# A change to a kernel

A Trainium2 kernel in raw Bass. Each change is traced through the code before it is run; then its result is given, and at the end why.

## The inputs

From the reference program:

~~~python
kernel_name = 'mk_cond_resid_d2_seqx_r2_710a6b'
~~~

The reference program's inputs, by name, type and shape:

~~~text
x: float32 [8, 512, 512]
cond_1024: float32 [8, 512]
mask_Bx1x1xS_ff0: float32 [8, 1, 1, 512]
L0_cond_c_attn_w: float32 [512, 1536]
L0_cond_c_attn_b: float32 [1536]
L0_cond_c_proj_w: float32 [512, 512]
L0_cond_c_proj_b: float32 [512]
L0_cond_uk_w: float32 [512, 512]
L0_cond_uk_b: float32 [512]
L0_cond_uv_w: float32 [512, 512]
L0_cond_uv_b: float32 [512]
L1_cond_Wx: float32 [512, 512]
L1_cond_Wh: float32 [512, 512]
L1_cond_b: float32 [512]
~~~

## The kernel

This version passes the check below. Parts that the changes do not touch are left out, as marked.

~~~python
from contextlib import ExitStack
import concourse.bass as bass
from concourse import mybir
P = 128
Q = 32
B = 8
S = 512
D = 512
H = 16
DH = D // H
C = D // P
HC = H // C
BLOCKS = S // P
PAIRS = B // 2
W = P // 2
PARTS = S // W
QUADS = 2
PAIRED = 2
TRIPS = PARTS * QUADS
UNITS = 2 * H
HEADS = TRIPS * UNITS
GROUPS = HEADS // HC
STEPS = W // QUADS
HALF = STEPS // 2
OUTS = S // HALF
SCALE = DH ** -0.5
ROOT = DH ** 0.5
BANK = 512
GROUP = 4
FIRST = S - W
PROBS = 5
TURNED = 6
ROOM = 3 * 2 * S
LOADS = 5
SPLIT_AT = (16, 16, 15, 15, 15, 15, 15, 15)
CHUNK_AT = (18, 18, 16, 16, 16, 16, 16, 16)
VTILES = 2
TURN_LAG = 2
PV_LAG = 8
F32 = mybir.dt.float32
F32R = mybir.dt.float32r
ALU = mybir.AluOpType
ACT = mybir.ActivationFunctionType
AX = mybir.AxisListType
WEIGHT_LOADS = 16 * 2
SETUP_LOADS = 16 * 9
SPLITS = (0, 2, 4, 6, 1, 3, 5, 7)
LAGS = {
    "DVE": {"xsplit": 0.7, "k": 0.2, "v": 0.2, "imgscore": 0.2, "score": 0.2, "turn": 0.2, "imgprob": 0.0,
            "total": 0.5, "norm": 0.2, "attnlow": 0.9, "proj": 0.2, "step": 0.1, "hist": 0.8,
            "vimg": 0.2, "wproj": 0.8},
    "ACT": {"xsplit": 0.0, "q": 0.2, "score": 0.8, "turn": 0.2, "imgprob": 0.2, "imgturn": 0.2,
            "rowturn": 0.2, "norm": 0.6, "step": 0.5, "out": 0.2, "wproj": 0.0},
    "POOL": {"mskload": 0.9, "mskscale": 1.0, "vstore": 1.0, "out": 1.0, "k": 0.7, "vimg": 1.6},
    "SP": {"xload": 0.8, "vimgload": 0.9, "k": 0.7, "kqload": 0.8, "vload": 0.5},
}
DENSE_KINDS = ("vfirst", "q", "k", "v", "imgscore", "imgturn", "rowturn", "proj", "out")
def block_of(g):
    return g // QUADS
def keys(g):
    return W * (block_of(g) + 1)
def tiles_of(g):
    return -(-keys(g) // P)
def tile_places():
    places, at = [], 0
    for group in range(GROUPS):
        size = 2 * keys(group // 8)
        if at + size > ROOM:
            at = 0
        over = [m + 1 for m, (_, begin, width) in enumerate(places) if at < begin + width and begin < at + size]
        places.append((max(over + [group - LOADS + 1, 0]), at, size))
        at += size
    return places
PLACES = tile_places()
def v_loads():
    counts = []
    for group in range(GROUPS):
        n = keys(group // 8)
        mine = 2 * (n // P > 0) + 2 * (n % P > 0)
        counts.append(mine + (counts[group - VTILES] if group >= VTILES else 0))
    return counts
V_LOADS = v_loads()
def main_order():
    out, seen, loads = [], set(), [("kqload", group, 0, 0.0) for group in range(GROUPS) if not PLACES[group][0]]
    loads += [("vload", group, 0, 0.0) for group in range(VTILES)]
    def emit(events):
        for event in events:
            out.append(event)
            seen.add(event[:3])
            for load in list(loads):
                trip, k = divmod(load[1], 8)
                if (("k", trip, k % C) if load[0] == "kqload" else ("vstore", trip, k // C)) in seen:
                    out.append(load)
                    loads.remove(load)
    def chunk(g, c):
        return [("q", g, c, 1.5), ("k", g, c, 1.5), ("imgscore", g, c, 0.5)]
    def values(g, e):
        return [("vfirst", g, e, 1.45), ("v", g, e, 1.45), ("vstore", g, e, 0.0)]
    def begin(g):
        return [("xsplit", g, k, 0.0) for k in range(2)]
    def finish(g):
        return ([("proj", g, c, 1.5) for c in range(C)] + [("xload", g + 2, 0, 0.0)] * (g + 2 < TRIPS)
                + [("finished", g, 0, 0.0)])
    emit([("mskload", 0, 0, 0.0), ("mskload", 0, 1, 0.0), ("mskscale", 0, 0, 0.0), ("mskscale", 0, 1, 0.0)]
         + chunk(0, 0) + [("vimg", 0, 0, 3.7)] + chunk(0, 1) + chunk(0, 2) + [("xload", 1, 0, 0.0)])
    side, until = [], 0
    for u in range(HEADS + 2 * H):
        g, h = divmod(u, UNITS)
        block, h2 = divmod(u, H)
        if h == 0 and g < TRIPS:
            side, until = (chunk(g, 3) + values(g, 0) if g == 0 else []) + values(g, 1), 9 if g else 5
        if g == 0 and h in (5, 6, 7, 8):
            emit([("wproj", 0, h - 5, 0.0)])
        if u == 9:
            emit([("vimgload", 0, 0, 0.0)])
        if h == 10 and 0 < g <= TRIPS:
            side, until = finish(g - 1), 12
        if g + 1 < TRIPS and h == SPLIT_AT[block_of(g)]:
            emit(begin(g + 1))
        if g + 1 < TRIPS and h == CHUNK_AT[block_of(g)]:
            side += chunk(g + 1, 0) + chunk(g + 1, 1) + chunk(g + 1, 2) + values(g + 1, 0) + chunk(g + 1, 3)
            until = UNITS - 1
        if h2 == 8 and 0 < block <= 2 * TRIPS:
            emit([("norm", block - 1, 0, 0.9)])
            if block < 2 * TRIPS:
                emit([("vimgload", block // 2, block % 2, 0.0)])
        if h2 == 9 and 0 < block <= 2 * TRIPS:
            emit([("attnlow", block - 1, 0, 0.0)])
            if block + 1 < 2 * TRIPS:
                emit([("mskscale", (block + 1) // 2, (block + 1) % 2, 0.0)])
        if u >= PV_LAG and (u - PV_LAG) % HC == 0 and u - PV_LAG < HEADS:
            v = (u - PV_LAG) // HC
            if v + VTILES < GROUPS:
                loads.append(("vload", v + VTILES, 0, 0.0))
            emit([("pv", v, 0, 0.1 + 0.213 * keys(v // 8) / P)])
        if TURN_LAG <= u < HEADS + TURN_LAG:
            v = u - TURN_LAG
            emit([("turn", v, 0, 0.05 + 0.11 * tiles_of(v // UNITS))])
        if u < HEADS:
            if u % HC == 0:
                emit([("score", v, 0, 0.06 + 0.06 * keys(g) / P) for v in range(u, u + HC)])
            if u % HC == HC - 1:
                loads += [("kqload", group, 0, 0.0) for group in range(GROUPS) if PLACES[group][0] == u // HC + 1]
            if h2 == 15 and block + 2 < 2 * TRIPS:
                emit([("mskload", (block + 2) // 2, block % 2, 0.0)])
        if 0 < block <= 2 * TRIPS:
            emit({1: [("imgprob", block - 1, 0, 0.0)], 2: [("total", block - 1, 0, 0.0)],
                  4: [("imgturn", block - 1, 0, 0.15)], 5: [("rowturn", block - 1, 0, 0.5)]}.get(h2, []))
        share = sum(w for *_, w in side) / max(until + 1 - h, 1)
        while side and (g >= TRIPS or h >= until or side[0][3] == 0.0 or share > side[0][3] / 2):
            share -= side[0][3]
            emit([side.pop(0)])
            if out[-1][0] == "vfirst":
                share -= side[0][3]
                emit([side.pop(0)])
    return out
def order():
    main = main_order()
    begins = {g: n for n, (kind, g, i, _) in enumerate(main) if (kind, i) == ("proj", 0)}
    ends = {g: n for n, (kind, g, i, _) in enumerate(main) if kind == "finished"}
    place = {}
    first, last = ends[QUADS - 1] + 1, begins[TRIPS - 1]
    whole = sum(w for *_, w in main[first:last])
    done, t = 0.0, 0
    for at in range(first, last):
        done += main[at][3]
        if main[at][0] == "score" and main[at][1] % HC < HC - 1:
            continue
        while (t < FIRST and at > ends[(t // W + 1) * QUADS - 1]
               and (done >= whole * (t + 0.5) / FIRST or at + 1 == last)):
            place.setdefault(at, []).append(t)
            t += 1
    plan = {name: [] for name in ("PE", "DVE", "ACT", "POOL", "SP")}
    clock = 0.0
    def put(kind, g, i, w):
        nonlocal clock
        plan["PE"].append((len(plan["PE"]), kind, g, i))
        clock += w
        for name, lags in LAGS.items():
            if kind == "k" and name == ("POOL" if g == 0 else "SP"):
                continue
            if kind in lags or (name, kind, g) == ("ACT", "xsteps", 0):
                plan[name].append((clock + lags.get(kind, 0.0), kind, g, i))
    def step(t):
        if t % GROUP == 0 and t < FIRST:
            put("xsteps", t // GROUP, 0, 0.9)
        put("step", t, 0, 1.05)
        if t % GROUP == GROUP - 1:
            put("hist", t // GROUP, 0, 0.0)
        if t >= FIRST and t // GROUP + 1 < S // GROUP:
            put("xpart", t // GROUP + 1, t % GROUP, 0.2)
        if t % HALF == 2 and t > HALF:
            put("out", t // HALF - 1, 0, 0.5)
    for at, (kind, g, i, w) in enumerate(main):
        put(kind, g, i, w)
        for t in place.get(at, []):
            step(t)
    for c in range(C):
        put("xpart", FIRST // GROUP, c, 0.2)
    for t in range(FIRST, S):
        step(t)
        clock += 0.7
    put("out", OUTS - 1, 0, 0.5)
    return {name: [event[1:] for event in sorted(plan[name], key=lambda event: event[0])] for name in plan}
def attention_recurrence(nc, x, cond, mask, w_qkv, b_qk, b_v, w_proj, b_proj, uk_w, uk_b, uv_w, uv_b,
                         w_x, w_h, b_h, ident_in, causal_in, headmask_in, out):
    ORDER = order()
    JOB, DONE, uses, turn, held = {}, {}, [0, 0, 0], 0, None
    for kind, g, i in ORDER["PE"]:
        if kind in DENSE_KINDS + ("turn",) and kind != "v":
            count = 2 if ("xsteps", 0, 0) in JOB else 3
            n = turn % count
            if n == held:
                turn += 1
                n = turn % count
            JOB["v" if kind == "vfirst" else kind, g, i] = n, uses[n]
            uses[n] += 1
            turn += 1
        if kind == "vfirst":
            held = n
        elif kind in DENSE_KINDS:
            held = None if kind == "v" else held
            DONE[kind, g, i] = len(DONE) + 1
        elif (kind, g) == ("xsteps", 0):
            JOB[kind, g, i] = 2, uses[2]
    with ExitStack() as ctx:
        def sb(name, shape, dt=F32):
            return ctx.enter_context(nc.sbuf_tensor(name, shape, dt))
        def sem(name):
            return ctx.enter_context(nc.semaphore(name))
        wqkv_hi = sb("wqkv_hi", [P, C, 3 * D], F32R)
        wqkv_lo = sb("wqkv_lo", [P, C, 3 * D], F32R)
        wproj_hi = sb("wproj_hi", [P, C, D], F32R)
        wproj_lo = sb("wproj_lo", [P, C, D], F32R)
        wx = sb("wx", [P, C, D])
        wh = sb("wh", [P, C, D])
        bqk = sb("bqk", [P, 2, C])
        bv = sb("bv", [P, D])
        bproj = sb("bproj", [P, C])
        bx = sb("bx", [P, C])
        ukb = sb("ukb", [P, C])
        ident = sb("ident", [P, P])
        causal = sb("causal", [P, W])
        xin = sb("xin", [P, 2, PAIRED, C, P])
        xT_hi = sb("xT_hi", [P, C, 2 * P], F32R)
        xT_lo = sb("xT_lo", [P, C, 2 * P], F32R)
        q = sb("q", [P, 2, C, 2 * P])
        knew = sb("knew", [P, C, 2 * P])
        k_tiles = sb("kt", [P, ROOM])
        vbuf = sb("vbuf", [P, 2 * D + VTILES * 2 * BLOCKS * P])
        msk = sb("msk", [P, 2, S])
        kimg = sb("kimg", [P, C, B, HC])
        bxrows = sb("bxrows", [P, P])
        vimg = sb("vimg", [2 * H, D])
        probs = sb("probs", [P, PROBS, S])
        probsT = sb("probsT", [P, TURNED, S])
        nmax = sb("nmax", [P, 2, H])
        nimg = sb("nimg", [P, 2, 2, H])
        rowsum = sb("rowsum", [P, 2, H])
        dimg = sb("dimg", [P, 2, H])
        pimg = sb("pimg", [P, 2, 2 * H])
        total = sb("total", [P, 2, H])
        rinv = sb("rinv", [P, 2, H])
        pimgT = sb("pimgT", [2 * H, P])
        attnT_hi = sb("attnT_hi", [P, C, 2 * P], F32R)
        attnT_lo = sb("attnT_lo", [P, C, 2 * P], F32R)
        x1T = sb("x1T", [P, C, 2 * P])
        spread = sb("spread", [P, 2, D])
        x1 = sb("x1", [P, C, 2, B * W])
        pre = sb("pre", [P, C, Q])
        states = sb("states", [P, 4 * (P + 1) + 4])
        hist = sb("hist", [P, 2, C, B, HALF])
        outs = sb("outs", [P, D])
        imgT = sb("imgT", [P, C, B])
        dense = [ctx.enter_context(nc.psum_tensor(f"dense{i}", [P, BANK], F32)) for i in range(2)]
        scores = [ctx.enter_context(nc.psum_tensor(f"scores{i}", [P, BANK], F32)) for i in range(HC)]
        pv = ctx.enter_context(nc.psum_tensor("pv", [P, BANK], F32))
        rec = ctx.enter_context(nc.psum_tensor("rec", [P, BANK], F32))
        banks = dense + [rec]
        vnew = vbuf[:, 0:2 * D].rearrange("p (e d) -> p e d", e=2)
        vtile = [vbuf[:, 2 * D + 2 * n * BLOCKS * P:2 * D + 2 * (n + 1) * BLOCKS * P]
                 .rearrange("p (b n d) -> p b n d", b=2, d=P) for n in range(VTILES)]
        rinvx = spread[:, 0, :].rearrange("p (h q) -> p h q", h=H)
        rbc = spread[:, 1, :].rearrange("p (c q) -> p c q", c=C)
        spare = probsT[:].rearrange("p a n -> p (a n)")
# ... lines 286 to 304 left out
        k_dram = nc.dram_tensor("k_dram", [B, C, P, S], F32, kind="Internal").ap()
        v_dram = nc.dram_tensor("v_dram", [B, S, D], F32, kind="Internal").ap()
        vimg_dram = nc.dram_tensor("vimg_dram", [B, H, D], F32, kind="Internal").ap()
# ... lines 308 to 336 left out
        shifted_ready = sem("shifted_ready")
        probs_ready = sem("probs_ready")
        turned_ready = sem("turned_ready")
# ... lines 340 to 360 left out
        def folded(ap):
            return ap.rearrange("p (j f c) -> p f j c", j=C, f=C)
        def bank(kind, g, i):
            return banks[JOB[kind, g, i][0]]
        def copied(kind, g, i):
            return dense_copied[JOB[kind, g, i][0]]
        def wait_bank(eng, kind, g, i):
            n, before = JOB[kind, g, i]
            if before:
                eng.wait_ge(dense_copied[n], before)
        def wait_dense(eng, kind, g, i):
            eng.wait_ge(dense_ready, DONE[kind, g, i])
        def wait_copied(eng, kind, g, i):
            n, before = JOB[kind, g, i]
            eng.wait_ge(dense_copied[n], before + 1)
        def turns_copied(group):
            return dict((JOB["turn", g, 0][0], JOB["turn", g, 0][1] + 1) for g in range(HC * group, HC * group + HC))
        def heads_tile(group):
            _, at, size = PLACES[group]
            return k_tiles[:, at:at + size].rearrange("p (b n) -> p b n", b=2)
        def rec_bank(k):
            return scores[0] if k >= FIRST // GROUP and k % 2 == 0 else rec
        def state_tile(t):
            s = t % GROUP
            at = P * s if s < GROUP - 1 else P * s + GROUP
            return states[:, at:at + P].rearrange("p (f q) -> p f q", f=C)
        def state_cells(t):
            return state_tile(t).rearrange("p f (b z) -> p f b z", z=GROUP)[:, :, :, (t + 1) % GROUP]
        def x1_cells(g, f, n):
            p, r = divmod(g, QUADS)
            return x1[:, f, p % 2, :].rearrange("p (m b s) -> p b m s", b=B, s=GROUP)[:, 4 * r + n]
        def x1_group(k):
            b, m = divmod(k, W // GROUP)
            return x1[:, :, b % 2, B * GROUP * m:B * GROUP * (m + 1)]
        def split_product(out, hi, lo, moving_hi, moving_lo, first, last):
            pe = nc.tensor
            pe.matmul(out, hi, moving_hi, start=first, stop=False)
            pe.matmul(out, hi, moving_lo, start=False, stop=False)
            return pe.matmul(out, lo, moving_hi, start=False, stop=last)
        def store_keys(eng, g, i, stored):
            p, r = divmod(g, QUADS)
            eng.dma_start(k_dram[4 * r:4 * r + 4, i, :, W * p:W * p + W].rearrange("b p t -> p b t"),
                          knew[:, i, :].rearrange("p (b t) -> p b t", b=4)).then_inc(stored, 16)
        def wait_stored(eng, g, i):
            if g:
                eng.wait_ge(k_stored[i], 16 * g)
            else:
                eng.wait_ge(k_stored_first[i], 16)
        def halves(e):
            return [(slice(None), slice(C // 2 * k, C // 2 * (k + 1)), slice(P * e, P * e + P)) for k in range(2)]
        def load_x(eng, g):
            p, r = divmod(g, QUADS)
            for k in range(2):
                for pair in range(PAIRED):
                    eng.dma_start(xin[:, g % 2, pair, 2 * k:2 * k + 2, :].rearrange("p f (e t) -> p (f e) t", e=2),
                                  x[p // 2 * PAIRS + 2 * r + pair, :, 2 * k:2 * k + 2, :]
                                  .rearrange("p f (e t) -> p (f e) t", e=2)[:, :, W * (p % 2):W * (p % 2) + W]
                                  ).then_inc(x_loaded[g % 2][k], 16)
        def x_halves(g, k):
            return xin[:, g % 2, :, 2 * k:2 * k + 2, :].rearrange("p b f t -> p f b t")
        def in_pairs(ap):
            return ap.rearrange("p f (b t) -> p f b t", b=PAIRED)
        block = ctx.enter_context(nc.Block())
        @block.sync
        def _(sp):
# ... lines 426 to 435 left out
            for kind, g, i in ORDER["SP"]:
# ... lines 437 to 442 left out
                elif kind == "vimgload":
                    if (g, i) == (0, 0):
                        sp.wait_ge(vimg_stored, 16)
                    else:
                        sp.wait_ge(attn_summed, 2 * g + i)
                    sp.dma_start(vimg[:], vimg_dram[4 * r + 2 * i:4 * r + 2 * i + 2].rearrange("b h d -> (b h) d")
# ... lines 449 to 452 left out
                elif kind == "kqload":
                    trip, k = divmod(g, 8)
                    p, r = divmod(trip, QUADS)
                    e, c = divmod(k, C)
                    wait_stored(sp, trip, c)
                    if PLACES[g][0]:
                        sp.wait_ge(scores_ready, HC * PLACES[g][0])
                    sp.dma_start(heads_tile(g), k_dram[4 * r + 2 * e:4 * r + 2 * e + 2, c, :, 0:keys(trip)]
                                 .rearrange("b p t -> p b t")).then_inc(tile_loaded[g % LOADS], 16)
                elif kind == "vload":
                    trip, k = divmod(g, 8)
                    p, r = divmod(trip, QUADS)
                    e, c = divmod(k, C)
                    sp.wait_ge(v_stored[e], 32 * (trip + 1))
                    if g >= VTILES:
                        sp.wait_ge(pv_done, g - VTILES + 1)
                    whole, left = divmod(keys(trip), P)
                    for b in range(2):
                        mine = v_dram[4 * r + 2 * e + b, 0:keys(trip), P * c:P * c + P]
                        if whole:
                            sp.dma_start(vtile[g % VTILES][:, b, 0:whole, :],
                                         mine[0:P * whole].rearrange("(n q) d -> q n d", q=P)
                                         ).then_inc(v_loaded[g % VTILES], 16)
                        if left:
                            sp.dma_start(vtile[g % VTILES][0:left, b, whole, :], mine[P * whole:P * whole + left]
                                         ).then_inc(v_loaded[g % VTILES], 16)
        @block.gpsimd
        def _(pool):
            for tile, a in ((ukb[:], uk_b), (bqk[:], b_qk), (causal[0:W, :], causal_in[0:W, 0:W]), (causal[W:P, :], causal_in[W:P, W:P]),
                            (bproj[:], b_proj), (bx[:], b_h),
                            (uvb, uv_b.rearrange("(a n) -> a n", a=1).broadcast_to([P, D])), (headmask, headmask_in),
                            (bv[:], b_v.rearrange("(a n) -> a n", a=1).broadcast_to([P, D]))):
                pool.dma_start(tile, a).then_inc(setup_loaded, 16)
            pool.wait_ge(setup_loaded, SETUP_LOADS)
            for kind, g, i in ORDER["POOL"]:
                p, r = divmod(g, QUADS)
                if kind == "mskload":
                    if g == 0:
                        pool.wait_ge(low_ready, C)
                    else:
                        pool.wait_ge(shifted_ready, UNITS * (g - 1) + H * (i + 1))
                    for b in range(2):
                        pool.dma_start(msk[W * b:W * b + W, i, 0:keys(g)],
                                       mask[4 * r + 2 * i + b, 0, 0:1, 0:keys(g)].broadcast_to([W, keys(g)])
                                       ).then_inc(msk_loaded[i], 16)
                elif kind == "vimg":
                    pool.wait_ge(image_ready, 2)
                    pool.dma_start(vimg_dram.rearrange("b h d -> (b h) d"), vimg_heads).then_inc(vimg_stored, 16)
                    for tile, w in ((wx, w_x), (wh, w_h)):
                        pool.dma_start(tile[:], w).then_inc(weights_loaded, 16)
                elif kind == "mskscale":
                    pool.wait_ge(msk_loaded[i], 32 * (g + 1))
                    pool.tensor_scalar(msk[:, i, 0:keys(g)], msk[:, i, 0:keys(g)], ROOT, None,
                                       ALU.mult).then_inc(mask_scaled, 1)
                    pool.wait_ge(mask_scaled, 2 * g + i + 1)
                    pool.tensor_tensor(msk[:, i, W * p:W * (p + 1)], msk[:, i, W * p:W * (p + 1)],
                                       causal[:], ALU.add).then_inc(mask_ready, 1)
                elif kind == "k":
                    wait_copied(pool, kind, g, i)
                    store_keys(pool, g, i, k_stored[i])
                elif kind == "vstore":
                    wait_copied(pool, "v", g, i)
                    for b in range(2):
                        pool.dma_start(v_dram[4 * r + 2 * i + b, W * p:W * p + W, :], vnew[W * b:W * b + W, i, :]
                                       ).then_inc(v_stored[i], 16)
                elif kind == "out":
                    wait_copied(pool, "out", g, 0)
                    pool.dma_start(out[:, g * HALF:(g + 1) * HALF, :], outs[:]).then_inc(out_stored, 16)
            pool.wait_ge(out_stored, 16 * OUTS)
            for e in range(2):
                pool.wait_ge(v_stored[e], 32 * TRIPS)
            pool.wait_ge(vimg_stored, 16)
        @block.scalar
        def _(act):
            def high_qkv(i):
                f, half = divmod(i, 2)
                act.wait_ge(qkv_loaded[i], 16)
                act.copy(wqkv_hi[:, f, W2 * half:W2 * (half + 1)], raw_qkv[i]).then_inc(high_ready, 1)
            for i in SPLITS[0:C]:
                high_qkv(i)
            for k in range(2):
                act.wait_ge(x_loaded[0][k], 32)
                act.copy(in_pairs(xT_hi[:, 2 * k:2 * k + 2, :]), x_halves(0, k)).then_inc(xT_high, 1)
            for i in SPLITS[C:2 * C]:
                high_qkv(i)
            for f, d in enumerate(scores):
                act.wait_ge(setup_turned, C + 2 + f)
                act.copy(wh[:, f, :], d[:, :]).then_inc(values_copied, 1)
            act.wait_ge(setup_loaded, SETUP_LOADS)
            def set_bias(k):
                if k == FIRST // GROUP:
                    act.wait_ge(shifted_ready, HEADS)
                act.copy(rec_bank(k)[:, 0:P], bxrows[:]).then_inc(bias_set, 1)
            for kind, g, i in ORDER["ACT"]:
                if kind == "xsplit":
                    act.wait_ge(x_loaded[g % 2][i], 32 * (g // 2 + 1))
                    wait_dense(act, "v", g - 1, 1)
                    act.copy(in_pairs(xT_hi[:, 2 * i:2 * i + 2, :]), x_halves(g, i)).then_inc(xT_high, 1)
                elif kind == "q":
                    wait_dense(act, kind, g, i)
                    act.activation(q[:, g % 2, i, :], bank(kind, g, i)[:, 0:2 * P], ACT.Identity,
                                   bias=bqk[:, 0, i:i + 1]).then_inc(copied(kind, g, i), 1)
                elif kind == "score":
                    trip, u = divmod(g, UNITS)
                    n = keys(trip)
                    e, h = divmod(u, H)
                    act.wait_ge(shifted_ready, g + 1)
                    act.activation(probs[:, g % PROBS, 0:n], probs[:, g % PROBS, 0:n], ACT.Exp, scale=-1.0,
                                   bias=nmax[:, e, h:h + 1], accum_out=rowsum[:, e, h:h + 1]).then_inc(probs_ready, 1)
                elif kind == "turn" and g % 2:
                    n = P * tiles_of(g // UNITS)
                    rows = slice(0, min(P, keys(g // UNITS)))
                    act.wait_ge(turned_ready, g + 1)
                    if g >= TURNED:
                        act.wait_ge(pv_done, (g - TURNED) // HC + 1)
                    act.copy(probsT[rows, g % TURNED, 0:n], bank(kind, g, 0)[rows, 0:n]).then_inc(copied(kind, g, 0), 1)
                elif kind == "wproj":
                    act.wait_ge(proj_loaded, 16 * C)
                    act.copy(wproj_hi[:, i, :], raw_proj[i]).then_inc(high_ready, 1)
                elif kind == "imgprob":
                    e = g % 2
                    act.wait_ge(dimg_ready, g + 1)
                    for b in range(2):
                        act.activation(pimg[W * b:W * b + W, e, H * b:H * b + H], dimg[W * b:W * b + W, e, :], ACT.Exp
                                       ).then_inc(pimg_ready, 1)
                elif kind == "imgturn":
                    wait_dense(act, kind, g, 0)
                    if g:
                        act.wait_ge(attn_summed, g)
                    act.copy(pimgT[:], bank(kind, g, 0)[0:2 * H, 0:P]).then_inc(copied(kind, g, 0), 1)
                elif kind == "rowturn":
                    wait_dense(act, kind, g, 0)
                    act.copy(spread[:, 1, :], bank(kind, g, 0)[:, :]).then_inc(copied(kind, g, 0), 1)
                elif kind == "norm":
                    for k, mine in enumerate(halves(g % 2)):
                        act.wait_ge(attn_ready, 2 * g + k + 1)
                        act.copy(attnT_hi[mine], x1T[mine]).then_inc(attn_high, 1)
                elif kind == "xsteps":
                    act.wait_ge(bank_marked, 1)
                    act.wait_ge(bx_turned, 1)
                    set_bias(0)
                elif kind == "out":
                    wait_dense(act, kind, g, 0)
                    if g:
                        act.wait_ge(out_stored, 16 * g)
                    act.copy(folded(outs[:]), bank(kind, g, 0)[:, :].rearrange("p (f j c) -> p f j c", f=C, j=C)
                             ).then_inc(copied(kind, g, 0), 1)
                elif kind == "step":
                    k, s = divmod(g, GROUP)
                    act.wait_ge(pre_ready, g + 1)
                    if s == GROUP - 1 and g < FIRST:
                        set_bias(k + 1)
                    if s == 0 and k:
                        act.wait_ge(hist_kept, k)
                    act.activation(state_cells(g), pre[:].rearrange("p f (b z) -> p f b z", z=GROUP)[:, :, :, s],
                                   ACT.Tanh).then_inc(h_ready, 1)
                    if s == GROUP - 1 and FIRST - 1 <= g < S - 1 - GROUP:
                        set_bias(k + 2)
        @block.vector
        def _(dve):
            def low_qkv(n):
                f, half = divmod(SPLITS[n], 2)
                part = slice(W2 * half, W2 * (half + 1))
                dve.wait_ge(high_ready, n + 1)
                dve.tensor_tensor(wqkv_lo[:, f, part], raw_qkv[SPLITS[n]], wqkv_hi[:, f, part].bitcast(F32), ALU.subtract
                                  ).then_inc(low_ready, 1)
            dve.memset(states[:], 0.0).then_inc(zeroed, 1)
            dve.memset(kimg[:], 0.0).then_inc(zeroed, 1)
            dve.memset(pimg[:], 0.0).then_inc(zeroed, 1)
            dve.wait_ge(zeroed, 3)
            dve.wait_ge(setup_turned, 1)
            dve.tensor_copy(imgT[:], pv[:, 0:C * B].rearrange("p (f b) -> p f b", f=C)).then_inc(setup_copied, 1)
            dve.tensor_copy(state_cells(-1), pv[:, 0:C * B].rearrange("p (f b) -> p f b", f=C)).then_inc(h_ready, 1)
            for f, d in enumerate(scores):
                dve.wait_ge(setup_turned, 2 + f)
                dve.tensor_copy(wx[:, f, :], d[:, :]).then_inc(setup_copied, 1)
            dve.wait_ge(setup_copied, 1)
            dve.tensor_copy(imgTx, imgT[:].unsqueeze(3).broadcast_to([P, C, B, H])).then_inc(setup_copied, 1)
            for n in range(C):
                low_qkv(n)
            for k in range(2):
                half = slice(2 * k, 2 * k + 2)
                dve.wait_ge(xT_high, k + 1)
                dve.tensor_tensor(in_pairs(xT_lo[:, half, :]), x_halves(0, k), in_pairs(xT_hi[:, half, :].bitcast(F32)),
                                  ALU.subtract).then_inc(xT_low, 1)
            dve.wait_ge(setup_loaded, SETUP_LOADS)
            dve.wait_ge(setup_product, 1)
            for j in range(HC):
                rows = slice(Q * j, Q * j + Q)
                dve.tensor_tensor(kimg[rows, :, :, j], rec[rows, 0:C * B].rearrange("p (c b) -> p c b", c=C),
                                  ukb[rows, :].unsqueeze(2).broadcast_to([Q, C, B]), ALU.add).then_inc(kimg_ready, 1)
            dve.wait_ge(kimg_ready, HC)
            dve.tensor_scalar(kimg[:], kimg[:], -SCALE, None, ALU.mult).then_inc(kimg_ready, 1)
            for n in range(C, 2 * C):
                low_qkv(n)
            for kind, g, i in ORDER["DVE"]:
                if kind == "xsplit":
                    half = slice(2 * i, 2 * i + 2)
                    dve.wait_ge(xT_high, 2 * g + i + 1)
                    dve.tensor_tensor(in_pairs(xT_lo[:, half, :]), x_halves(g, i), in_pairs(xT_hi[:, half, :].bitcast(F32)),
                                      ALU.subtract).then_inc(xT_low, 1)
                elif kind == "vimg":
                    dve.wait_ge(setup_product, 2)
                    dve.tensor_tensor(vimg_all, scores[0][:, :], uvb, ALU.add).then_inc(image_ready, 1)
                    dve.wait_ge(image_ready, 1)
                    dve.tensor_tensor(vimg_heads, vimg_all, headmask, ALU.mult).then_inc(image_ready, 1)
                elif kind == "wproj":
                    dve.wait_ge(high_ready, 2 * C + i + 1)
                    dve.tensor_tensor(wproj_lo[:, i, :], raw_proj[i], wproj_hi[:, i, :].bitcast(F32), ALU.subtract
                                      ).then_inc(low_ready, 1)
                    if i == C - 1:
                        dve.tensor_copy(pre[:], bx[:].unsqueeze(2).broadcast_to([P, C, Q])).then_inc(bx_spread, 1)
                        dve.wait_ge(bx_spread, 1)
                        dve.transpose(bxrows[:], pre_all).then_inc(bx_turned, 1)
                elif kind == "k":
                    wait_dense(dve, kind, g, i)
                    if g:
                        wait_stored(dve, g - 1, i)
                    dve.tensor_scalar(knew[:, i, :], bank(kind, g, i)[:, 0:2 * P], bqk[:, 1, i:i + 1], None,
                                      ALU.add).then_inc(copied(kind, g, i), 1)
                elif kind == "v":
                    wait_dense(dve, kind, g, i)
                    if g:
                        dve.wait_ge(v_stored[i], 32 * g)
                    dve.tensor_tensor(vnew[:, i, :], bank(kind, g, i)[:, :], bv[:], ALU.add
                                      ).then_inc(copied(kind, g, i), 1)
                elif kind == "imgscore":
                    wait_dense(dve, kind, g, i)
                    dve.tensor_copy(nimg[:, g % 2, :, HC * i:HC * i + HC],
                                    bank(kind, g, i)[:, 0:2 * HC].rearrange("p (e j) -> p e j", e=2)
                                    ).then_inc(copied(kind, g, i), 1)
                elif kind == "score":
                    trip, u = divmod(g, UNITS)
                    n = keys(trip)
                    e, h = divmod(u, H)
                    dve.wait_ge(scores_ready, g + 1)
                    if g >= PROBS:
                        dve.wait_ge(turned_ready, g - PROBS + 1)
                    if h == 0:
                        dve.wait_ge(mask_ready, 2 * trip + e + 1)
                    if h % HC == 0:
                        wait_copied(dve, "imgscore", trip, h // HC)
                    dve.tensor_tensor_reduce(out=probs[:, g % PROBS, 0:n], in0=scores[g % HC][:, 0:n],
                                             in1=msk[:, e, 0:n], scale=-SCALE, scalar=nimg[:, trip % 2, e, h:h + 1],
                                             op0=ALU.add, op1=ALU.min, accum_out=nmax[:, e, h:h + 1]
                                             ).then_inc(shifted_ready, 1)
                elif kind == "turn" and g % 2 == 0:
                    n = P * tiles_of(g // UNITS)
                    rows = slice(0, min(P, keys(g // UNITS)))
                    dve.wait_ge(turned_ready, g + 1)
                    if g >= TURNED:
                        dve.wait_ge(pv_done, (g - TURNED) // HC + 1)
                    dve.tensor_copy(probsT[rows, g % TURNED, 0:n], bank(kind, g, 0)[rows, 0:n]).then_inc(copied(kind, g, 0), 1)
                elif kind == "imgprob":
                    e = g % 2
                    dve.wait_ge(shifted_ready, H * (g + 1))
                    dve.tensor_tensor(dimg[:, e, :], nmax[:, e, :], nimg[:, g // 2 % 2, e, :], ALU.subtract).then_inc(dimg_ready, 1)
                elif kind == "total":
                    e = g % 2
                    dve.wait_ge(pimg_ready, 2 * g + 2)
                    dve.wait_ge(probs_ready, H * (g + 1))
                    for b in range(2):
                        mine = slice(W * b, W * b + W)
                        dve.tensor_tensor(total[mine, e, :], rowsum[mine, e, :], pimg[mine, e, H * b:H * b + H], ALU.add
                                          ).then_inc(total_ready, 1)
                    dve.wait_ge(total_ready, 2 * g + 2)
                    dve.reciprocal(rinv[:, e, :], total[:, e, :]).then_inc(recip_ready, 1)
                    dve.wait_ge(recip_ready, g + 1)
                    if g == 0:
                        dve.wait_ge(vimg_stored, 16)
                    dve.tensor_copy(rinvx, rinv[:, e, :].unsqueeze(2).broadcast_to([P, H, Q])).then_inc(rinv_ready, 1)
                elif kind == "norm":
                    dve.wait_ge(attn_summed, g + 1)
                    wait_copied(dve, "rowturn", g, 0)
                    for mine in halves(g % 2):
                        chunks = mine[1]
                        dve.tensor_tensor(x1T[mine], pv[:, :].rearrange("p (c q) -> p c q", c=C)[:, chunks, :],
                                          rbc[:, chunks, :], ALU.mult).then_inc(attn_ready, 1)
                elif kind == "attnlow":
                    for k, mine in enumerate(halves(g % 2)):
                        dve.wait_ge(attn_high, 2 * g + k + 1)
                        dve.tensor_tensor(attnT_lo[mine], x1T[mine], attnT_hi[mine].bitcast(F32),
                                          ALU.subtract).then_inc(attn_split, 1)
                elif kind == "proj":
                    wait_dense(dve, kind, g, i)
                    if i == 0 and g >= 2 * QUADS:
                        dve.wait_ge(hist_kept, W // GROUP * (g // QUADS - 1))
                    for b in range(4):
                        cells, mine = slice(W * b, W * b + W), slice(W * (b % 2), W * (b % 2) + W)
                        last = dve.scalar_tensor_tensor(
                            out=x1_cells(g, i, b), in0=bank(kind, g, i)[:, cells].rearrange("p (m s) -> p m s", s=GROUP),
                            scalar=bproj[:, i:i + 1],
                            in1=xin[:, g % 2, b // 2, i, mine].rearrange("p (m s) -> p m s", s=GROUP),
                            op0=ALU.add, op1=ALU.add)
                    last.then_inc(copied(kind, g, i), 1)
                elif kind == "step":
                    dve.wait_ge(rec_ready, g + 1)
                    dve.transpose(pre_all, rec_bank(g // GROUP)[:, 0:P]).then_inc(pre_ready, 1)
                elif kind == "hist":
                    dve.wait_ge(h_ready, GROUP * (g + 1) + 1)
                    o, at = divmod(GROUP * g, HALF)
                    if at == 0 and o > 1:
                        wait_dense(dve, "out", o - 2, 0)
                    dve.tensor_tensor(hist[:, o % 2, :, :, at:at + GROUP], diagonal,
                                      x1_group(g).rearrange("p f (b s) -> p f b s", s=GROUP), ALU.add
                                      ).then_inc(hist_kept, 1)
        @block.tensor
        def _(pe):
            pe.wait_ge(key_loaded, 48)
            for f in range(C):
                last = pe.transpose(pv[:, B * f:B * f + B], cond_sb[:, P * f:P * f + P], ident[0:B, 0:B])
            last.then_inc(setup_turned, 1)
            for f, d in enumerate(scores):
                for o in range(C):
                    last = pe.transpose(d[:, P * o:P * o + P], uk_raw[:, o, P * f:P * f + P], ident[:])
                last.then_inc(setup_turned, 1)
            pe.wait_ge(setup_copied, 1 + C)
            for c in range(C):
                for f in range(C):
                    last = pe.matmul(rec[:, B * c:B * c + B], wx[:, f, P * c:P * c + P], imgT[:, f, :],
                                     start=f == 0, stop=f == C - 1)
            last.then_inc(setup_product, 1)
            pe.wait_ge(value_loaded, 16)
            for f, d in enumerate(scores):
                for o in range(C):
                    last = pe.transpose(d[:, P * o:P * o + P], uv_raw[:, o, P * f:P * f + P], ident[:])
                last.then_inc(setup_turned, 1)
            for kind, g, i in ORDER["PE"]:
                if kind == "vfirst":
                    wait_bank(pe, "v", g, i)
                elif kind in DENSE_KINDS:
                    if kind != "v":
                        wait_bank(pe, kind, g, i)
                    d = bank(kind, g, i)
# ... lines 787 to 798 left out
                elif kind in ("vfirst", "v"):
                    mine = slice(P * i, P * i + P)
                    for f in range(C // 2) if kind == "vfirst" else range(C // 2, C):
                        last = split_product(bank("v", g, i)[:, :], xT_hi[:, f, mine], xT_lo[:, f, mine],
                                             wqkv_hi[:, f, 2 * D:3 * D], wqkv_lo[:, f, 2 * D:3 * D],
# ... lines 804 to 806 left out
                elif kind == "vimg":
# ... lines 808 to 811 left out
                    last.then_inc(setup_product, 1)
                elif kind == "imgscore":
                    if (g, i) == (0, 0):
                        pe.wait_ge(kimg_ready, HC + 1)
# ... lines 816 to 822 left out
                    last.then_inc(dense_ready, 1)
                elif kind == "score":
                    trip, u = divmod(g, UNITS)
                    n = keys(trip)
# ... lines 827 to 841 left out
                    last.then_inc(scores_ready, 1)
                elif kind == "turn":
                    n = keys(g // UNITS)
                    pe.wait_ge(probs_ready, g + 1)
                    wait_bank(pe, kind, g, 0)
                    for at in range(0, n, P):
                        last = pe.transpose(bank(kind, g, 0)[0:min(P, n - at), at:at + P],
                                            probs[:, g % PROBS, at:min(at + P, n)], ident[:])
                    last.then_inc(turned_ready, 1)
                elif kind == "pv":
# ... lines 852 to 867 left out
                    last.then_inc(pv_done, 1)
                elif kind == "imgturn":
                    pe.wait_ge(pimg_ready, 2 * g + 2)
                    pe.transpose(d[0:2 * H, 0:P], pimg[:, g % 2, :], ident[:]).then_inc(dense_ready, 1)
# ... lines 872 to 877 left out
                elif kind == "norm":
                    wait_copied(pe, "imgturn", g, 0)
                    pe.wait_ge(vimg_loaded, 16 * (g + 1))
                    for c in range(C):
# ... lines 882 to 894 left out
                elif kind in ("xsteps", "xpart"):
# ... lines 896 to 903 left out
                    pe.wait_ge(bias_set, g + 1)
                    for f in range(C) if kind == "xsteps" else (i,):
                        for j in range(C):
                            pe.matmul(rec_bank(g)[Q * j:Q * j + Q, 0:P], x1_group(g)[:, f],
# ... lines 908 to 925 left out
def kernel(x, cond_1024, mask_Bx1x1xS_ff0, L0_cond_c_attn_w, L0_cond_c_attn_b, L0_cond_c_proj_w,
# ... lines 927 to 938 left out
    def folded(a, axis):
        axis %= a.ndim
        cut = a.reshape(a.shape[:axis] + (C, C, Q) + a.shape[axis + 1:])
        return np.swapaxes(cut, axis, axis + 1).reshape(a.shape)
    def chunked(a):
        return np.swapaxes(a.reshape((C, P) + a.shape[1:]), 0, 1)
# ... lines 945 to 960 left out
    aps = {name: nc.dram_tensor(name, a.shape, mybir.dt.from_np(a.dtype), kind="ExternalInput").ap()
           for name, a in arrays.items()}
    out = nc.dram_tensor("out", (B, S, D), F32, kind="ExternalOutput").ap()
# ... lines 964 to 966 left out
~~~

## The check

Each version is built for the chip and then run in the instruction-level simulator with its race detector on. The run must end, and the outputs must be finite and agree with the reference within bounds. A version can fail by a data race, a semaphore race, a deadlock, NaN or inf, wrong values, a read of memory that it has not written, or a refusal by the build. The simulator fills memory that was never written with NaN and refuses most reads of bytes that still belong to an earlier tile.

## Change 1, to the kernel above

~~~diff
--- before.py
+++ after.py
@@ -28,15 +28,15 @@
 BANK = 512
 GROUP = 4
 FIRST = S - W
-PROBS = 5
+PROBS = 7
 TURNED = 6
-ROOM = 3 * 2 * S
+ROOM = 2 * 2 * S
 LOADS = 5
 SPLIT_AT = (16, 16, 15, 15, 15, 15, 15, 15)
 CHUNK_AT = (18, 18, 16, 16, 16, 16, 16, 16)
 VTILES = 2
-TURN_LAG = 2
-PV_LAG = 8
+TURN_LAG = 4
+PV_LAG = 10
 F32 = mybir.dt.float32
 F32R = mybir.dt.float32r
 ALU = mybir.AluOpType
@@ -54,6 +54,7 @@
     "POOL": {"mskload": 0.9, "mskscale": 1.0, "vstore": 1.0, "out": 1.0, "k": 0.7, "vimg": 1.6},
     "SP": {"xload": 0.8, "vimgload": 0.9, "k": 0.7, "kqload": 0.8, "vload": 0.5},
 }
+NEXT = {"DVE": 0.7, "ACT": 0.9}
 DENSE_KINDS = ("vfirst", "q", "k", "v", "imgscore", "imgturn", "rowturn", "proj", "out")
 def block_of(g):
     return g // QUADS
@@ -180,7 +181,8 @@
             if kind == "k" and name == ("POOL" if g == 0 else "SP"):
                 continue
             if kind in lags or (name, kind, g) == ("ACT", "xsteps", 0):
-                plan[name].append((clock + lags.get(kind, 0.0), kind, g, i))
+                behind = g % HC * NEXT.get(name, 0.0) if kind == "score" else 0.0
+                plan[name].append((clock + lags.get(kind, 0.0) + behind, kind, g, i))
     def step(t):
         if t % GROUP == 0 and t < FIRST:
             put("xsteps", t // GROUP, 0, 0.9)
~~~

### Trace

1. Hunks in order.
 - `PROBS` 5→7: ring of `probs`, its index `g % PROBS`, and the DVE wait `g - PROBS + 1`.
 - `ROOM` 3072→2048: `k_tiles` and `PLACES`, hence the waits and emission points of `kqload`.
 - `TURN_LAG` 2→4 and `PV_LAG` 8→10: positions of `turn` and `pv` in the PE order, and of `vload`.
 - New `NEXT`: DVE 0.7, ACT 0.9.
 - `put`: adds `g % HC * NEXT` to the sort key of `score` on DVE and ACT. This reorders those two queues; PE order is untouched by it.

2. Space. `probs` gains 2·512·4 = 4096 bytes per partition and `k_tiles` loses 1024·4 = 4096. The sum is unchanged, so no overflow arises.

3. `probs` ring. DVE `score` g waits `turned_ready` ≥ g−6, which means turn g−7, the last PE reader of slot g%7, is done. ACT writes that slot in place before the turn, which waits `probs_ready` ≥ g+1. The ring closes.

4. `PLACES`. Sizes run from 128 to 1024 floats, so every tile fits in 2048. Does any tile overlap its immediate predecessor? At the start of block 7 one tile lies at 896..1920, and the next wraps to 0..1024: they overlap, giving place value n for group n. Its load is listed at u = 4n−1, emitted after the turn at u = 4n, ahead of score group n. It waits `scores_ready` ≥ 4n, which PE reaches without group n. This costs a stall only. The `vload` key for that stretch falls after four scores of 0.3 each, beyond the 0.8 lag of `kqload`, so SP is not blocked by it.

5. PE order with the new lags. At u = 4n, turn 4n−4 is emitted, then scores 4n..4n+3. `pv` v is emitted at u = 4v+10, while turn 4v+3 is emitted at u = 4v+7. All four transposes precede their `pv`. `TURNED` = 6: turn g's copy waits for `pv` (g−6)//4. For g = 11 that is `pv` 1, emitted at u = 14, ahead of turn 11 at u = 15. PE order is consistent here.

6. Key shifts in numbers. Trip 0 has keys = 64, so a score weighs 0.09, a turn 0.16 (one tile), and a `pv` 0.2065. Is there other PE weight between u = 9 and u = 15? `side` for trip 0 has `until` = 5 and drains at h = 5; the next `side` arrives at h = `CHUNK_AT[0]` = 18. The `imgturn` and `norm` events need block > 0. `wproj` and `vimgload` weigh 0, and recurrence steps start only after `ends[QUADS - 1]`. The stretch carries scores, turns and `pv` alone.

7. Let T be the clock after score 11 (batch at u = 8). Clocks then run: turn 5 T+0.16; `pv` 0 T+0.367; turn 6 T+0.527; turn 7 T+0.687; turn 8 T+0.847; scores 12–15 end T+1.207; turn 9 T+1.367; `pv` 1 T+1.573; turn 10 T+1.733; turn 11 T+1.893.

8. ACT keys. Score 11: T + 0.8 + 3·0.9 = T+3.5. Turn 11: T + 1.893 + 0.2 = T+2.093. Is turn 11 real work on ACT? Yes: `kind == "turn" and g % 2` holds for 11. So the ACT program issues turn 11 before score 11.

9. Does that close a cycle? ACT at turn 11 executes `act.wait_ge(turned_ready, g + 1)`, value 12. `turned_ready` is raised only by PE turns, and the twelfth is PE turn 11. PE turn 11 first executes `pe.wait_ge(probs_ready, g + 1)`, value 12. `probs_ready` is raised by the ACT `score` branch alone, once per score; the twelfth is score 11, behind the waiting instruction in the same ACT stream. ACT's queue is strict FIFO by the Trainium skill's PSUM page, so score 11 cannot pass it. Neither side can proceed.

10. DVE shows the same fault. Score 11 has key T+0.2+2.1 = T+2.3; turn 10 has T+1.933 and goes first. It needs PE turn 10, which follows PE score 15. Score 15 rewrites `scores[3]`, read by DVE score 11; the wait for that is in lines left out, so this second cycle is not needed for the verdict.

11. Could an earlier failure intervene? The ring and tile checks in steps 3 and 4 closed, the cast of operands is unchanged, and the earlier batch at u = 4 has side weight behind it. The ACT cycle in step 9 depends on no timing: it is fixed by program order. Forecast: the run stops with PE and ACT (or DVE slightly ahead of them) waiting on one another in trip 0, around heads 10 and 11.

Verdict before the run: it deadlocks (chance of passing: 3 in 100).

### Result

The version failed with a data race.

~~~text
PsumBankConflict: PSUM bank conflict (core 0): PE WRITE(scores2) and the earlier DVE READ(scores2) both use PSUM bank 4, partitions 0-31, and nothing orders them: the earlier instruction is DVE instruction #71 and engine PE is only synchronized with DVE instructions through #70.
Prior Instruction I-5674 : DVE TENSOR_TENSOR_REDUCE_ADD_MIN wait:S[turned_ready]>=4 out=[dt.float32@probs_set+1536:[[3584, 128], [1, 64]], dt.float32@nmax_set+10:[[32, 128], [1, 1]]] in=[dt.float32@scores2_set:[[512, 128], [1, 64]], dt.float32@msk_set:[[1024, 128], [1, 64]], dt.float32@nimg_set+10:[[64, 128], [1, 1]], -0.1767766952966369] isa_opcode=174 verify=True op_name=TENSOR_TENSOR_REDUCE_ADD_MIN rd1_en=True subdim=0 shape=CustomDveShape.TTSS imm2=0.0 row=1 perf_max=0 stateful=False 
Current Instruction I-11058 :  PE Matmult wait:S[shifted_ready]>=11 out=[dt.float32@scores2_set:[[512, 64], [1, 64]]] in=[dt.float32@kt_set+131456:[[2048, 32], [1, 64]], dt.float32@q_set+131840:[[2048, 32], [1, 64]]] start_tensor_calc=True stop_tensor_calc=True tile_size=(32, 64) tile_position=(64, 0) 
~~~

## Trying a fix

The message sets PE's write of `scores2`, waiting `shifted_ready` >= 11, against DVE's reduce at `nmax`+10, that is head 10. PE's writer is likely score 14; its wait line is left out. That count means head 10 only if DVE takes scores in order. With T the clock after score 11, DVE keys are: score 9 T+0.72, score 12 T+1.137, score 10 T+1.51, score 11 T+2.3. Score 12 is therefore DVE's eleventh increment. The flat `NEXT` steps, 2.1 over four heads, exceed the 0.937 between batches at 64 keys. ACT has the same slip, plus turn 11 before score 11. With the waits on running counts left as they are, a repair must keep both queues monotone. Scaling the step by row length in `put` does so for both and keeps 0.7 and 0.9 at full rows.

~~~diff
--- before.py
+++ after.py
@@ -182,5 +182,5 @@
                 continue
             if kind in lags or (name, kind, g) == ("ACT", "xsteps", 0):
-                behind = g % HC * NEXT.get(name, 0.0) if kind == "score" else 0.0
+                behind = g % HC * NEXT.get(name, 0.0) * keys(g // UNITS) / S if kind == "score" else 0.0
                 plan[name].append((clock + lags.get(kind, 0.0) + behind, kind, g, i))
     def step(t):
~~~

At 64 keys the last head is delayed 0.26 on DVE and 0.34 on ACT, below the smallest batch gap, 0.937. At 512 keys the delays are 2.1 and 2.7 against about 3.2. ACT score 11 gets T+1.14, before PE turn 11 at T+1.893, so the second cycle goes too. Space is unchanged. The remaining risk is a hidden fault from `ROOM` or the longer lags, perhaps in a staging alias in lines left out; the printed rings hold. Chance of passing: 80 in 100.

The patched version passed the check.

The run confirms that scaled steps pass the check; the patched version was not run on a chip. On the printed keys both queues keep head order, so the patch cures the fault by ordering alone. It gives up most of the spread on short rows. In change 1, on the printed keys, DVE has score 12 at T+1.137 before score 10 at T+1.51. So score 12 is the eleventh increment and score 10 the twelfth. The count of 11 is reached without head 10. PE's score wait and the staging alias were guesses at left-out lines.

## Why change 1 failed

A wait on a running count protects a named head only if the count cannot be reached before that head's increment. A queue in ascending head order gives that; here DVE gives its first eleven increments, score 12's among them, before head 10's. The PSUM page of the Trainium skill gives the other half: two engines on one bank and quadrant must be ordered. The original kernel was protected by one lag for all scores. That page says that the hardware does not arbitrate, and nothing in this order holds the write of score 14 back until head 10 has been read.

The trace in hindsight. Step 10 put DVE score 11 at T+2.3 and step 7 had the clocks for scores 12–15, yet neither score 10 nor score 11 was compared with score 12. Steps 3 and 9 assumed that a count of g+1 means that head g is done.

Step 3's "The ring closes" therefore does not hold: ACT's queue has score 8 (T+0.53) before score 7 (T+1.05), so the eighth increment of `probs_ready` is score 8's, and the count of 8 for which PE turn 7 waits does not mean that score 7's slot is written. Step 9's "the twelfth is score 11" does not hold either. On the printed keys turn 11 (T+2.093) precedes both score 10 and score 11 on ACT, so at most eleven increments come before it. The ACT–PE cycle thus survives on those keys, beyond the race; the run reported the race, not a deadlock.

Step 11 denied any earlier failure, and the run reported one.

Step 10's DVE cycle does not follow: if score 15 likely waits for `shifted_ready` of 12, scores 0 to 10 and 12 supply that count without score 11.

The patched version does not have the ACT cycle: score 11 has T+1.1375, ahead of turn 11 at T+2.093.

To carry over. When a change adds a per-item offset to a key that sorts an engine's queue, compare the last items of one batch with the first of the next, then check that every wait on a running count still names the item it is meant to protect.
